# A change to a kernel

A Trainium2 kernel in Tile. Each change is traced through the code before it is run; then its result is given, and at the end why.

## The inputs

From the reference program:

~~~python
kernel_name = 'mk_xattn_ffn_d2_seqx_r2_a0cdf3'
~~~

The reference program's inputs, by name, type and shape:

~~~text
x: float32 [2, 2048, 512]
ctx_1024: float32 [2, 128, 512]
mask_BxS2_bf0: bool [2, 128]
mask_1x1xSxS2_bk0: bool [1, 1, 2048, 128]
L0_xattn_Wq: float32 [512, 1024]
L0_xattn_Wk: float32 [512, 1024]
L0_xattn_Wv: float32 [512, 1024]
L0_xattn_Wo: float32 [1024, 512]
L0_xattn_ln_g: float32 [512]
L0_xattn_ln_b: float32 [512]
L0_ffn_clip_x: float32 [1]
L0_ffn_clip_down: float32 [1]
L0_ffn_w_gate: float32 [1408, 512]
L0_ffn_w_up: float32 [1408, 512]
L0_ffn_w_down: float32 [512, 1408]
L1_xattn_Wq: float32 [512, 512]
L1_xattn_bq: float32 [512]
L1_xattn_Wk: float32 [512, 512]
L1_xattn_bk: float32 [512]
L1_xattn_Wv: float32 [512, 512]
L1_xattn_bv: float32 [512]
L1_xattn_Wo: float32 [512, 512]
L1_xattn_bo: float32 [512]
L1_ffn_Wg: float32 [512, 512]
L1_ffn_bg: float32 [512]
L1_ffn_We: float32 [8, 512, 512]
L1_ffn_be: float32 [8, 512]
~~~

## The kernel

This version passes the check below. Parts that the changes do not touch are left out, as marked.

~~~python
import math
from contextlib import ExitStack
import numpy as np
import concourse.bass as bass
import concourse.tile as tile
from concourse import bass_isa, mybir
from concourse._compat import with_exitstack
from concourse.masks import make_identity
F32 = mybir.dt.float32
BF16 = mybir.dt.bfloat16
I32 = mybir.dt.int32
U32 = mybir.dt.uint32
U8 = mybir.dt.uint8
I8 = mybir.dt.int8
AF = mybir.ActivationFunctionType
ALU = mybir.AluOpType
AX = mybir.AxisListType
PSUM = bass.MemoryType.PSUM
DRAM = bass.MemoryType.DRAM
P = 128
B, S, T, D = 2, 2048, 128, 512
ND = D // P
NT = B * S // P
TPB = S // P
H0, DH0 = 16, 64
E0 = H0 * DH0
NG = H0 // 4
GROK = 30.0
H1, DH1 = 16, 32
I = 1408
NI = I // P
NE = 8
EPS = 1e-5
DX = D + 4
NTA = 22
NJA = NTA - (NE - 1)
NJB = NT - NJA + NE - 1
NOWHERE = float(2**20)
QMAX = 127.0
MAGIC = 12582912.0
MASKED = 1e-9
B0 = 256
NB0 = B0 // P
BF = 512
NBF = BF // P
# ... lines 46 to 48 left out
def two_layers(ctx: ExitStack, tc: tile.TileContext, a, out):
    nc = tc.nc
    x_in = a["x"].rearrange("b (t p) d -> (b t) p d", p=P)
    out_t = out.rearrange("b (t p) d -> (b t) p d", p=P)
    const = ctx.enter_context(tc.tile_pool(name="const", bufs=1))
    xres = ctx.enter_context(tc.tile_pool(name="xres", bufs=1))
    small = ctx.enter_context(tc.tile_pool(name="small", bufs=4))
    dram = ctx.enter_context(tc.tile_pool(name="dram", bufs=1, space=DRAM))
    def load(dst, src):
        nc.sync.dma_start(out=dst, in_=src)
    ident = const.tile([P, P], F32, name="ident")
    make_identity(nc, ident)
    minus_half = const.tile([P, 1], F32, name="minus_half")
    nc.vector.memset(minus_half, -0.5)
    xw = [xres.tile([P, DX], F32, name=f"x{n}") for n in range(NT)]
    xs = [x[:, :D] for x in xw]
    def variance(x):
        st = small.tile([P, nc.vector.BN_STATS_DIM], F32, name="st")
        nc.vector.bn_stats(out=st, in_=x)
        mv = small.tile([P, nc.vector.BN_AGGR_DIM], F32, name="mv")
        nc.vector.bn_aggr(out=mv, in_=st)
        return mv
    def rsqrt_eps(dst, var):
        ve = small.tile([P, 1], F32, name="ve")
        nc.vector.tensor_scalar(ve, var, EPS, None, ALU.add)
        nc.gpsimd.tensor_tensor(dst, ve, minus_half, ALU.pow)
    def center(dst, x, mean, scale):
        nc.vector.tensor_scalar(dst, x, mean, scale, ALU.subtract, ALU.mult)
    def norm(dst, x):
        mv = variance(x)
        r = small.tile([P, 1], F32, name="r")
        rsqrt_eps(r, mv[:, 1:2])
        center(dst, x, mv[:, 0:1], r)
    def transposed(psum, src, n=ND):
        pt = psum.tile([P, n, P], F32, name="pt", tag="m")
        for c in range(n):
            nc.tensor.transpose(pt[:, c, :], src[:, c * P : (c + 1) * P], ident)
        return pt
    ffd = ExitStack()
    ffdp = ffd.enter_context(tc.tile_pool(name="ffd", bufs=1, side="right"))
    wdT = ffdp.tile([P, NI, D], BF16, name="wdT")
    sd = ffdp.tile([P, ND], F32, name="sd")
    sdb = ffdp.tile([P, D], F32, name="sdb")
    hmax = ffdp.tile([P, NT // NBF * NI], F32, name="hmax")
    ffu = ExitStack()
    ffup = ffu.enter_context(tc.tile_pool(name="ffu", bufs=1, side="right"))
    wgT = ffup.tile([P, ND, I], BF16, name="wgT")
    wuT = ffup.tile([P, ND, I], BF16, name="wuT")
    sg = ffup.tile([P, NI], F32, name="sg")
    su = ffup.tile([P, NI], F32, name="su")
    identb = ffup.tile([P, P], BF16, name="identb")
    nc.vector.tensor_copy(identb, ident)
    ones = ffup.tile([P, P], F32, name="ones")
    nc.vector.memset(ones, 1.0)
    mean1 = ffup.tile([P, NT], F32, name="mean1")
    rstd1 = ffup.tile([P, NT], F32, name="rstd1")
    amax1 = ffup.tile([P, NT], F32, name="amax1")
    wqs = [pool.tile([P, 2, 2, D], F32, name=f"wq{i}") for i, pool in enumerate((ffdp, ffup))]
    wk1, wv1 = (w.rearrange("p c o f -> p (c o) f") for w in wqs)
    h_first = wqs[0].rearrange("p c o f -> p (c o f)")[:, : NI * P].rearrange("p (i q) -> p i q", i=NI)
    hi_first = wqs[0].rearrange("p c o f -> p (c o f)")[:, NI * P : NI * P * 5 // 4].bitcast(I8)
    hi_first = hi_first.rearrange("p (i q) -> p i q", i=NI)
    kept = {}
    for name in ("L0_ffn_clip_x", "L0_ffn_clip_down"):
        clip = small.tile([P, 1], F32, name="clip")
        load(clip, a[name].partition_broadcast(P))
        sig = const.tile([P, 1], F32, name=f"kept_{name}")
        nc.scalar.activation(sig, clip, AF.Exp, scale=-1.0)
        nc.vector.tensor_scalar(sig, sig, 1.0, None, ALU.add)
        nc.vector.reciprocal(sig, sig)
        kept[name] = sig
    with ExitStack() as l0:
        w0 = l0.enter_context(tc.tile_pool(name="w0", bufs=1))
        psm = l0.enter_context(tc.tile_pool(name="psm", bufs=2, space=PSUM))
        psq = l0.enter_context(tc.tile_pool(name="psq", bufs=1, space=PSUM))
        pss = l0.enter_context(tc.tile_pool(name="pss", bufs=1, space=PSUM))
        kTe = w0.tile([P, NG, B * T], F32, name="kTe")
        kTo = w0.tile([P, NG, B * T], F32, name="kTo")
        vh = [w0.tile([P, H0, DH0], F32, name=f"vh{b}") for b in range(B)]
        lng = w0.tile([P, ND], F32, name="lng")
        lnb = w0.tile([P, ND], F32, name="lnb")
        pad = w0.tile([P, B], F32, name="pad")
        wo = w0.tile([P, E0 // P, D], F32, name="wo")
        with ExitStack() as kv:
            tmp = kv.enter_context(tc.tile_pool(name="kvtmp", bufs=1))
            cx = [tmp.tile([P, D], F32, name=f"cx{b}") for b in range(B)]
            for b in range(B):
                load(cx[b], a["ctx_1024"][b])
            load(lng, a["L0_xattn_ln_g"].rearrange("(c p) -> p c", p=P))
            load(lnb, a["L0_xattn_ln_b"].rearrange("(c p) -> p c", p=P))
            padu = tmp.tile([P, B], U8, name="padu")
            load(padu, a["mask_pad"].rearrange("b k -> k b"))
            wk = tmp.tile([P, ND, 2, E0 // 2], F32, name="wk")
            load(wk, a["L0_xattn_Wk"].rearrange("(c p) o f -> p c o f", p=P))
            cosk = tmp.tile([P, T], F32, name="cosk")
            sink = tmp.tile([P, T], F32, name="sink")
            load(cosk, a["rope_cos"][:, :T])
            load(sink, a["rope_sin"][:, :T])
            wv = tmp.tile([P, ND, E0], F32, name="wv")
            load(wv, a["L0_xattn_Wv"].rearrange("(c p) f -> p c f", p=P))
            for i, w in enumerate(wqs):
                load(w, a["L0_xattn_Wq"][2 * i * P : 2 * (i + 1) * P].rearrange("(c p) o f -> p c o f", p=P))
            order = [b * TPB + j * NB0 + t for j in range(TPB // NB0) for b in range(B) for t in range(NB0)]
            for n in order[: 2 * NB0]:
                load(xs[n], x_in[n])
            load(wo, a["L0_xattn_Wo"].rearrange("(c p) f -> p c f", p=P))
            for n in order[2 * NB0 :]:
                load(xs[n], x_in[n])
            nc.vector.tensor_scalar(pad, padu, -1e30, None, ALU.mult)
            kvT = tmp.tile([P, ND, B * T], F32, name="kvT")
            for b in range(B):
                cn = tmp.tile([P, D], F32, name=f"cn{b}")
                norm(cn, cx[b])
                pt = transposed(psm, cn)
                for c in range(ND):
                    nc.scalar.activation(
                        kvT[:, c, b * T : (b + 1) * T], pt[:, c, :], AF.Identity,
                        bias=lnb[:, c : c + 1], scale=lng[:, c : c + 1],
                    )
            for g in range(NG):
                pk = psm.tile([P, 2, B * T], F32, name="pk", tag="m")
                for par in range(2):
                    for c in range(ND):
                        nc.tensor.matmul(
                            pk[:, par, :], wk[:, c, par, g * P : (g + 1) * P], kvT[:, c, :],
                            start=(c == 0), stop=(c == ND - 1),
                        )
                for b in range(B):
                    rope(nc, tmp, pk[:, 0, b * T : (b + 1) * T], pk[:, 1, b * T : (b + 1) * T], cosk, sink,
                         kTe[:, g, b * T : (b + 1) * T], kTo[:, g, b * T : (b + 1) * T], T)
            for b in range(B):
                for f in range(E0 // D):
                    pv = psq.tile([P, D], F32, name="pv", tag="pw", bufs=NB0)
                    for c in range(ND):
                        nc.tensor.matmul(
                            pv, kvT[:, c, b * T : (b + 1) * T], wv[:, c, f * D : (f + 1) * D],
                            start=(c == 0), stop=(c == ND - 1),
                        )
                    h = D // DH0
                    nc.scalar.copy(vh[b][:, f * h : (f + 1) * h, :], pv.rearrange("p (h e) -> p h e", e=DH0))
        wtmp = l0.enter_context(tc.tile_pool(name="wtmp", bufs=2))
        mid = l0.enter_context(tc.tile_pool(name="mid", bufs=2))
        def quantised(w, scale):
            cols = w.shape[1]
            am = small.tile([P, 1], F32, name="am")
            nc.vector.tensor_reduce(am, w, AX.X, ALU.max, apply_absolute_value=True)
            nc.vector.tensor_scalar(scale, am, 1.0 / QMAX, None, ALU.mult)
            inv = small.tile([P, 1], F32, name="inv")
            nc.vector.reciprocal(inv, scale)
            nc.vector.tensor_scalar(w, w, inv, MAGIC, ALU.mult, ALU.add)
            wb = wtmp.tile([P, cols], BF16, name=f"wb_{cols}", bufs=2 if cols == D else 1)
            nc.vector.tensor_scalar(wb, w, MAGIC, None, ALU.subtract)
            return wb
        def gate_up_in(name, i):
            w = wtmp.tile([P, D], F32, name="w_in", tag="w_in")
            load(w, a[name][i * P : (i + 1) * P, :])
            return w
        def gate_up(w, dst, scales, i):
            wb = quantised(w, scales[:, i : i + 1])
            def turn():
                pt = psm.tile([P, ND, P], BF16, name="ptb", tag="m")
                for c in range(ND):
                    nc.tensor.transpose(pt[:, c, :], wb[:, c * P : (c + 1) * P], identb)
                nc.scalar.copy(dst[:, :, i * P : (i + 1) * P], pt)
            return turn
        def down_in(j):
            w = wtmp.tile([P, I], F32, name="w_down", tag="w_down", bufs=1)
            load(w, a["L0_ffn_w_down"][j * P : (j + 1) * P, :])
            return w
        def down(w, j):
            wb = quantised(w, sd[:, j : j + 1])
            def turn():
                for i in range(0, NI, 4):
                    n = min(4, NI - i)
                    pt = psm.tile([P, 4, P], BF16, name="ptb", tag="m")
                    for c in range(n):
                        nc.tensor.transpose(pt[:, c, :], wb[:, (i + c) * P : (i + c + 1) * P], identb)
                    nc.scalar.copy(wdT[:, i : i + n, j * P : (j + 1) * P], pt[:, :n, :])
            return turn
        makes = [(gate_up_in, ("L0_ffn_w_gate", i), gate_up, (wgT, sg, i)) for i in range(NI)]
        makes += [(gate_up_in, ("L0_ffn_w_up", i), gate_up, (wuT, su, i)) for i in range(NI)]
        makes += [(down_in, (j,), down, (j,)) for j in range(ND)]
        blocks = [(j, b) for j in range(S // B0) for b in range(B)]
        tiles = [[b * TPB + j * NB0 + t for t in range(NB0)] for j, b in blocks]
        nu = len(blocks) * NG
        tabs, norms, xns, xnTs, ropes, qs, prs, atts, pws = {}, {}, {}, {}, {}, {}, {}, {}, {}
        sc = pss.tile([P, 4, 512], F32, name="sc")
        def normed(k):
            for t, n in enumerate(tiles[k]):
                mv = variance(xs[n])
                ve = small.tile([P, 1], F32, name="ve")
                nc.vector.tensor_scalar(ve, mv[:, 1:2], 1.0 + EPS, EPS * EPS, ALU.mult, ALU.add)
                rr = small.tile([P, 1], F32, name="rr")
                nc.gpsimd.tensor_tensor(rr, ve, minus_half, ALU.pow)
                norms[k, t] = mv, rr
        def centered(k):
            xns[k] = []
            for t, n in enumerate(tiles[k]):
                mv, rr = norms[k, t]
                xn = mid.tile([P, D], F32, name="xn")
                center(xn, xs[n], mv[:, 0:1], rr)
                xns[k].append(xn)
        def turned(k, c0):
            if c0 == 0:
                xnTs[k] = mid.tile([P, ND, B0], F32, name="xnT")
            pt = psm.tile([P, 2, B0], F32, name="pt", tag="m")
            for c in range(2):
                for t, xn in enumerate(xns[k]):
                    nc.tensor.transpose(pt[:, c, t * P : (t + 1) * P], xn[:, (c0 + c) * P : (c0 + c + 1) * P], ident)
            for c in range(2):
                nc.scalar.activation(
                    xnTs[k][:, c0 + c, :], pt[:, c, :], AF.Identity,
                    bias=lnb[:, c0 + c : c0 + c + 1], scale=lng[:, c0 + c : c0 + c + 1],
                )
        def queries(u, par):
            k, g = divmod(u, NG)
            j, b = blocks[k]
            if par == 0:
                if b == 0 and g == 0:
                    tabs[j] = []
                    for name in ("rope_cos", "rope_sin"):
                        tab = mid.tile([P, B0], F32, name=name)
                        load(tab, a[name][:, j * B0 : (j + 1) * B0])
                        tabs[j].append(tab)
                ropes[u] = [mid.tile([P, B0], F32, name=f"rt{i}", bufs=1) for i in range(4)]
            pq, rt = psm.tile([P, B0], F32, name="pq", tag="m"), ropes[u]
            for c in range(ND):
                nc.tensor.matmul(
                    pq, wqs[c // 2][:, c % 2, par, g * P : (g + 1) * P], xnTs[k][:, c, :], start=(c == 0), stop=(c == ND - 1)
                )
            cos, sin = tabs[j]
            if par == 0:
                nc.vector.tensor_tensor(rt[0], pq, cos, ALU.mult)
                nc.vector.tensor_tensor(rt[1], pq, sin, ALU.mult)
                return
            qs[u] = [mid.tile([P, B0], F32, name=f"q{i}") for i in range(2)]
            nc.vector.tensor_tensor(rt[2], pq, sin, ALU.mult)
            nc.gpsimd.tensor_tensor(qs[u][0], rt[0], rt[2], ALU.subtract)
            nc.vector.tensor_tensor(rt[3], pq, cos, ALU.mult)
            nc.gpsimd.tensor_tensor(qs[u][1], rt[3], rt[1], ALU.add)
        def scores(u):
            k, g = divmod(u, NG)
            j, b = blocks[k]
            for par, k_ in ((0, kTe), (1, kTo)):
                for h in range(4):
                    rows = slice(32 * h, 32 * h + 32)
                    nc.tensor.matmul(
                        sc[:, h, :B0], k_[rows, g, b * T : (b + 1) * T], qs[u][par][rows, :],
                        start=(par == 0), stop=(par == 1), tile_position=(32 * h, 0),
                    )
            prs[u] = pr = mid.tile([P, 4, B0], F32, name="pr")
            nc.scalar.activation(pr, sc[:, :, :B0], AF.Tanh, scale=1.0 / (math.sqrt(DH0) * GROK))
            nc.scalar.activation(pr, pr, AF.Exp, bias=pad[:, b : b + 1], scale=GROK)
            if j == 0:
                nc.gpsimd.affine_select(
                    out=pr[:, :, :P], in_=pr[:, :, :P], pattern=[[0, 4], [1, P]],
                    compare_op=ALU.is_ge, fill=0.0, base=0, channel_multiplier=-1,
                )
        def mixed(u):
            k, g = divmod(u, NG)
            b = blocks[k][1]
            atts[u] = mid.tile([P, 2, B0], F32, name="att")
            for at, lhs in enumerate((None, 0, 32)):
                for h in range(4):
                    nc.tensor.matmul(
                        sc[32 * h : 32 * h + 32, at, B0:],
                        ones[:, :32] if lhs is None else vh[b][:, 4 * g + h, lhs : lhs + 32],
                        prs[u][:, h, :], start=True, stop=True, tile_position=(0, 32 * h),
                    )
            rd = mid.tile([P, B0], F32, name="rd", bufs=1)
            nc.vector.reciprocal(rd, sc[:, 0, B0:])
            nc.vector.tensor_tensor(atts[u], sc[:, 1:3, B0:], rd.unsqueeze(1).to_broadcast([P, 2, B0]), ALU.mult)
        def projected(u, t):
            k, g = divmod(u, NG)
            if g == 0:
                pws[k, t] = psq.tile([P, D], F32, name="pw", tag="pw", bufs=NB0)
            pw = pws[k, t]
            for f in range(2):
                nc.tensor.matmul(
                    pw, atts[u][:, f, t * P : (t + 1) * P], wo[:, 2 * g + f, :],
                    start=(g == 0 and f == 0), stop=(g == NG - 1 and f == 1),
                )
        def finished(k, t):
            n = tiles[k][t]
            nc.vector.tensor_tensor(xs[n], xs[n], pws[k, t], ALU.add)
            mv = variance(xs[n])
            nc.vector.tensor_copy(mean1[:, n : n + 1], mv[:, 0:1])
            rsqrt_eps(rstd1[:, n : n + 1], mv[:, 1:2])
        def largest(k, t):
            n = tiles[k][t]
            xn = mid.tile([P, D], F32, name="xn1", bufs=1)
            center(xn, xs[n], mean1[:, n : n + 1], rstd1[:, n : n + 1])
            nc.vector.tensor_reduce(amax1[:, n : n + 1], xn, AX.X, ALU.max, apply_absolute_value=True)
        def steps_along(j):
            dg = wtmp.tile([P, P], F32, name="dg", bufs=1)
            nc.vector.tensor_scalar(dg, ident, sd[:, j : j + 1], None, ALU.mult)
            pd = psm.tile([P, P], F32, name="pdg", tag="m")
            nc.tensor.matmul(pd, ones, dg, start=True, stop=True)
            nc.scalar.copy(sdb[:, j * P : (j + 1) * P], pd)
        turns = {}
        nblk = len(blocks)
        loaded = []
        with tc.manual_schedule(engines={mybir.EngineType.PE, mybir.EngineType.DVE}):
            for k in range(2):
                normed(k)
                centered(k)
                if k == 0:
                    for c in range(0, ND, 2):
                        turned(0, c)
            for u in range(2):
                for par in range(2):
                    queries(u, par)
            for u in range(nu + 2):
                k, g = divmod(u, NG)
                if u < nu:
                    scores(u)
                if u + 2 < nu:
                    queries(u + 2, 0)
                elif 1 < u < nu:
                    projected(u - 2, 0)
                if 0 < u <= nu:
                    mixed(u - 1)
                if u + 2 < nu:
                    queries(u + 2, 1)
                if u > 1:
                    for t in range(0 if u + 2 < nu or u >= nu else 1, NB0):
                        projected(u - 2, t)
                if g < 2 and k + 1 < nblk:
                    turned(k + 1, 2 * g)
                if u in turns:
                    turns[u]()
                if g == 1 and k > 0:
                    for t in range(NB0):
                        finished(k - 1, t)
                    largest(k - 1, 0)
                if g == 2:
                    if k > 0:
                        largest(k - 1, 1)
                    if k + 2 < nblk:
                        normed(k + 2)
                        centered(k + 2)
                if g in (0, NG - 1) and u > 1:
                    if makes and not loaded:
                        load_, args, _, _ = makes[0]
                        loaded.append(load_(*args))
                    elif makes:
                        _, _, make, args = makes.pop(0)
                        turns[u + 1] = make(loaded.pop(), *args)
                        if makes:
                            load_, args, _, _ = makes[0]
                            loaded.append(load_(*args))
                if nu - 5 <= u < nu - 1:
                    steps_along(u - nu + 5)
# ... lines 402 to 404 left out
            largest(nblk - 1, 1)
    sched = ctx.enter_context(ExitStack())
    sched.enter_context(tc.manual_schedule(engines={mybir.EngineType.PE}))
    x_dram = dram.tile([NT * P, DX], F32, name="x_dram")
    h_dram = dram.tile([NT, P, NI, P], F32, name="h_dram")
    l1 = ctx.enter_context(ExitStack())
    w1 = l1.enter_context(tc.tile_pool(name="w1", bufs=1, reuse_waits="tile"))
    at = l1.enter_context(ExitStack())
    wa = at.enter_context(tc.tile_pool(name="wa", bufs=1, reuse_waits="tile"))
    wq1 = wa.tile([P, ND, D], F32, name="wq1")
    wo1 = wa.tile([P, ND, D], F32, name="wo1")
    kT1 = wa.tile([P, ND, B * T], F32, name="kT1")
    v1 = [wa.tile([P, D], F32, name=f"v1_{b}") for b in range(B)]
    wgate = wa.tile([P, ND, D], F32, name="wgate")
    beparts = w1.tile([P, D], BF16, name="beparts")
    sel = w1.tile([P, NE + 1, P], BF16, name="sel")
    bq = wa.tile([P, ND], F32, name="bq")
    bob = wa.tile([P, D], F32, name="bob")
    masks = wa.tile([P, TPB, T], U8, name="masks")
    ones1 = wa.tile([P, DH1], F32, name="ones1")
    def table(shape, pattern, base=0, channel=0, dtype=BF16):
        ti = w1.tile([P, *shape], I32, name="ti", tag="ti")
        nc.gpsimd.iota(ti, pattern=pattern, base=base, channel_multiplier=channel)
        t = w1.tile([P, *shape], dtype, name=f"t{len(tables)}")
        tables.append(t)
        nc.vector.tensor_copy(t, ti)
        return t
# ... lines 432 to 437 left out
    before = w1.tile([P, P], BF16, name="before")
    nc.vector.memset(before, 1.0)
    nc.gpsimd.affine_select(
        out=before, in_=before, pattern=[[1, P]], compare_op=ALU.is_ge, fill=0.0, base=-1, channel_multiplier=-1
    )
    onesb = w1.tile([P, P], BF16, name="onesb")
    nc.vector.memset(onesb, 1.0)
    hot = w1.tile([P, NT, NE], BF16, name="hot")
    cum = w1.tile([P, NT + 1, NE], BF16, name="cum")
    nc.vector.memset(cum[:, 0, :], 0.0)
    def act_step(psum, name, column_maxima):
        m = small.tile([P, 1], F32, name="m")
        nc.vector.tensor_reduce(m, column_maxima, AX.X, ALU.max)
        mb = small.tile([P, P], F32, name="mb", bufs=1)
        nc.vector.tensor_copy(mb, m.to_broadcast([P, P]))
        pm = psum.tile([P, P], F32, name="pm", tag="m")
        nc.tensor.transpose(pm, mb, ident)
        gm = small.tile([P, 1], F32, name="gm")
        nc.vector.tensor_reduce(gm, pm, AX.X, ALU.max)
        step = const.tile([P, 1], F32, name=f"step_{name}")
        nc.vector.tensor_scalar(step, gm, kept[name], 1.0 / QMAX, ALU.mult, ALU.mult)
        inv = const.tile([P, 1], F32, name=f"inv_{name}")
        nc.vector.reciprocal(inv, step)
        return step, inv
    with ExitStack() as up:
        psm = up.enter_context(tc.tile_pool(name="psm_ff", bufs=2, space=PSUM))
        psg = up.enter_context(tc.tile_pool(name="psg_ff", bufs=3, space=PSUM))
        work = up.enter_context(tc.tile_pool(name="ffwork", bufs=3, reuse_waits="tile"))
        kv = up.enter_context(tc.tile_pool(name="kv1", bufs=1, reuse_waits="tile"))
        ctxT = kv.tile([P, ND, B * T], F32, name="ctxT")
        cxs = [kv.tile([P, D], F32, name=f"cx{b}") for b in range(B)]
        bk = kv.tile([P, ND], F32, name="bk")
        bvb = kv.tile([P, D], F32, name="bvb")
        for b in range(B):
            nc.scalar.dma_start(out=cxs[b], in_=a["ctx_1024"][b])
        nc.scalar.dma_start(out=bk, in_=a["L1_xattn_bk"].rearrange("(c p) -> p c", p=P))
        load(bvb, a["L1_xattn_bv"].partition_broadcast(P))
# ... lines 475 to 483 left out
        def keys(f):
            pk = psm.tile([P, B * T], F32, name="pk", tag="m")
            for c in range(ND):
                nc.tensor.matmul(
                    pk, wk1[:, c, f * P : (f + 1) * P], ctxT[:, c, :], start=(c == 0), stop=(c == ND - 1)
                )
            nc.scalar.activation(kT1[:, f, :], pk, AF.Identity, bias=bk[:, f : f + 1])
        def values(b):
            pv = psm.tile([P, D], F32, name="pv", tag="m")
            for c in range(ND):
                nc.tensor.matmul(
                    pv, ctxT[:, c, b * T : (b + 1) * T], wv1[:, c, :], start=(c == 0), stop=(c == ND - 1)
                )
            def rest():
                nc.scalar.copy(v1[b], pv)
                nc.gpsimd.tensor_tensor(v1[b], v1[b], bvb, ALU.add)
            return rest
# ... lines 501 to 505 left out
        rsx = kv.tile([P, NT], F32, name="rsx")
        nc.vector.tensor_scalar(rsx, rstd1, isx, None, ALU.mult)
        gsc = kv.tile([P, NI], F32, name="gsc")
        nc.vector.tensor_scalar(gsc, sg, sx, None, ALU.mult)
        usc = kv.tile([P, NI], F32, name="usc")
        nc.vector.tensor_scalar(usc, su, sx, None, ALU.mult)
        xqs, xqTs = {}, {}
        def quantised_x(n):
            xi = work.tile([P, D], I8, name="xi", bufs=2)
            center(xi, xs[n], mean1[:, n : n + 1], rsx[:, n : n + 1])
            xqs[n] = work.tile([P, D], BF16, name="xq", bufs=4)
            nc.vector.tensor_copy(xqs[n], xi)
        def turned_x(n):
            blk, t = divmod(n, NBF)
            if t == 0:
                xqTs[blk] = work.tile([P, ND, BF], BF16, name="xqT", bufs=2)
            pt = psm.tile([P, ND, P], BF16, name="ptx", tag="m")
            for c in range(ND):
                nc.tensor.transpose(pt[:, c, :], xqs[n][:, c * P : (c + 1) * P], identb)
            nc.scalar.copy(xqTs[blk][:, :, t * P : (t + 1) * P], pt)
# ... lines 526 to 532 left out
        bparts = kv.tile([NE + 1, 3, D], BF16, name="bparts")
        brest = kv.tile([NE + 1, D], F32, name="brest")
# ... lines 535 to 539 left out
        be_dram = dram.tile([3, NE + 1, D], BF16, name="be_dram")
# ... lines 541 to 543 left out
        rowi = kv.tile([P, 1], I32, name="rowi")
        nc.gpsimd.iota(rowi, pattern=[[0, 1]], base=0, channel_multiplier=1)
        nc.vector.tensor_scalar(rowi, rowi, 15, None, ALU.bitwise_and)
        rowf = kv.tile([P, 1], F32, name="rowf")
        nc.vector.tensor_copy(rowf, rowi)
        ei_ = kv.tile([P, NE + 1], I32, name="ei_")
        nc.gpsimd.iota(ei_, pattern=[[1, NE + 1]], base=0, channel_multiplier=0)
        nc.vector.tensor_scalar(sel, ei_.unsqueeze(2).to_broadcast([P, NE + 1, P]), rowf, None, ALU.is_equal)
        for blk in range(NT // NBF):
            for i in range(NI):
                pg = psg.tile([P, BF], F32, name="pg")
                pu = psg.tile([P, BF], F32, name="pu")
# ... lines 556 to 561 left out
                gate = work.tile([P, BF], F32, name="gate")
                nc.scalar.activation(gate, pg, AF.Silu, scale=gsc[:, i : i + 1])
                h = work.tile([P, NBF, P], F32, name="h", bufs=4)
# ... lines 565 to 582 left out
        E = mybir.EngineType
        sched.close()
        sched.enter_context(tc.manual_schedule(engines={E.PE, E.DVE, E.Activation, E.Pool}))
# ... lines 586 to 589 left out
        nc.scalar.activation(hi_first, h_first, AF.Identity, scale=ish)
# ... lines 591 to 593 left out
    psm = l1.enter_context(tc.tile_pool(name="psm_l1", bufs=4, space=PSUM))
    pss = l1.enter_context(tc.tile_pool(name="pss_l1", bufs=1, space=PSUM))
    big = at.enter_context(tc.tile_pool(name="big1", bufs=1))
    mid = at.enter_context(tc.tile_pool(name="mid1", bufs=2))
    dwn = ExitStack()
    work = dwn.enter_context(tc.tile_pool(name="ffdown", bufs=2, side="right", reuse_waits="tile"))
    his, hbs = {0: hi_first}, {}
    def rounded(n):
        if 0 < n < NT:
            h = work.tile([P, NI, P], F32, name="hq", bufs=3)
            load(h, h_dram[n])
            his[n] = work.tile([P, NI, P], I8, name="hi")
            nc.scalar.activation(his[n], h, AF.Identity, scale=ish)
    def widened(n):
        if n < NT:
            hbs[n] = work.tile([P, NI, P], BF16, name="hb")
            nc.vector.tensor_copy(hbs[n], his[n])
    def down(n):
        py = psm.tile([P, D], F32, name="py", tag="m")
        for i in range(NI):
            nc.tensor.matmul(py, hbs[n][:, i, :], wdT[:, i, :], start=(i == 0), stop=(i == NI - 1))
        y = work.tile([P, D], F32, name="y")
        nc.vector.tensor_tensor(y, py, sdb, ALU.mult)
        nc.gpsimd.tensor_tensor(xs[n], xs[n], y, ALU.add)
    xTs, qTs, keeps, ss_, sums, rw_, pTs_, mix, os_ = {}, {}, {}, {}, {}, {}, {}, {}, {}
    xn1s = {}
    def normed(n):
        mv = variance(xs[n])
        r = small.tile([P, 1], F32, name="r")
        rsqrt_eps(r, mv[:, 1:2])
        def rest():
            xn1s[n] = mid.tile([P, D], F32, name="xn1")
            center(xn1s[n], xs[n], mv[:, 0:1], r)
        return rest
    def turned1(n):
        blk, t = divmod(n, NB1)
        if t == 0:
            xTs[blk] = big.tile([P, ND, B1], F32, name="xT1")
        pt = transposed(psm, xn1s[n])
        nc.scalar.copy(xTs[blk][:, :, t * P : (t + 1) * P], pt)
    def queries(blk, fs):
        if blk not in qTs:
            qTs[blk] = mid.tile([P, ND, B1], F32, name="qT1")
        for f in fs:
            pq = psm.tile([P, B1], F32, name="pq", tag="m")
            for c in range(ND):
                nc.tensor.matmul(
                    pq, wq1[:, c, f * P : (f + 1) * P], xTs[blk][:, c, :], start=(c == 0), stop=(c == ND - 1)
                )
            nc.scalar.activation(
                qTs[blk][:, f, :], pq, AF.Identity, bias=bq[:, f : f + 1], scale=1.0 / math.sqrt(DH1)
            )
    def kept_keys(n):
        keeps[n] = mid.tile([P, T], F32, name="keep", bufs=1)
        nc.vector.tensor_scalar(keeps[n], masks[:, n % TPB, :], -1.0, 1.0, ALU.mult, ALU.add)
    def scores(n):
        b, qT, t = n // TPB, qTs[n // NB1], n % NB1
        sc = pss.tile([P, 4, 4, T], F32, name="sc1")
# ... lines 652 to 659 left out
        for half in range(2):
            s = big.tile([P, 8, T], F32, name=f"s1_{half}")
# ... lines 662 to 665 left out
            mx = small.tile([P, 8], F32, name="mx")
            nc.vector.tensor_reduce(mx, s, AX.X, ALU.max, negate=True)
            ss_[n].append((s, mx))
    def exponentials(n):
        sums[n] = small.tile([P, 16], F32, name="sums")
        for half, (s, mx) in enumerate(ss_[n]):
            for h in range(8):
                accum = {} if half else {"accum_out": sums[n][:, h : h + 1]}
                nc.scalar.activation(s[:, h, :], s[:, h, :], AF.Exp, bias=mx[:, h : h + 1], **accum)
    def summed(n):
        nc.vector.tensor_reduce(sums[n][:, 8:], ss_[n][1][0], AX.X, ALU.add)
        rs = small.tile([P, 4, 4], F32, name="rs")
        nc.vector.reciprocal(rs, sums[n].rearrange("p (r c) -> p c r", c=4))
        rw_[n] = mid.tile([P, 4, P], F32, name="rw", bufs=1)
        nc.gpsimd.tensor_copy(
            rw_[n].rearrange("p c (r f) -> p c r f", f=DH1), rs.unsqueeze(3).to_broadcast([P, 4, 4, DH1])
        )
    def turned(n):
        pTs_[n] = pTs = []
        for r in range(4):
            s = ss_[n][r // 2][0][:, 4 * (r % 2) : 4 * (r % 2) + 4, :]
            pt = transposed(psm, s.rearrange("p h k -> p (h k)"))
            nc.scalar.copy(s, pt)
            pTs.append(s)
    def mixed(n):
        b, pTs = n // TPB, pTs_[n]
        pr = psm.tile([P, 4, P], F32, name="pr1", tag="m")
        po = psm.tile([P, 4, P], F32, name="po1", tag="m")
# ... lines 694 to 702 left out
        oT = mid.tile([P, 4, P], F32, name="oT", bufs=1)
        nc.scalar.copy(oT, pr)
        mix[n] = po, oT
    def weighed(n):
        po, oT = mix[n]
        nc.vector.tensor_tensor(oT, po, oT, ALU.mult)
        os_[n] = oT
    def projected(n):
        nc.gpsimd.tensor_tensor(xs[n], xs[n], bob, ALU.add)
        pw = psm.tile([P, D], F32, name="pw1", tag="m")
        for c in range(ND):
            nc.tensor.matmul(pw, os_[n][:, c, :], wo1[:, c, :], start=(c == 0), stop=(c == ND - 1))
        nc.vector.tensor_tensor(xs[n], xs[n], pw, ALU.add)
    xn2, xn2T, pls, picks = {}, {}, {}, {}
    def normed2(n):
        mv = variance(xs[n])
        nc.vector.tensor_copy(xw[n][:, D : D + 1], mv[:, 0:1])
        r = xw[n][:, D + 1 : D + 2]
        rsqrt_eps(r, mv[:, 1:2])
        xn2[n] = mid.tile([P, D], F32, name="xn2", bufs=1)
        return lambda: center(xn2[n], xs[n], mv[:, 0:1], r)
    def turned2(n):
        pt = transposed(psm, xn2[n])
        xn2T[n] = mid.tile([P, ND, P], F32, name="xnT1", bufs=1)
        nc.scalar.copy(xn2T[n], pt)
    def logits(n):
        pl = pls[n] = psm.tile([P, D], F32, name="pl", tag="m")
        nc.tensor.matmul(pl, sel[:, NE, :], beparts, start=True, stop=False)
        for c in range(ND):
            nc.tensor.matmul(pl, xn2T[n][:, c, :], wgate[:, c, :], start=False, stop=(c == ND - 1))
        m8 = small.tile([P, 8], F32, name="m8")
        nc.vector.max(out=m8, in_=pl)
        negm = small.tile([P, 1], F32, name="negm")
        nc.vector.tensor_scalar(negm, m8[:, 0:1], -1.0, None, ALU.mult)
        i8 = small.tile([P, 8], U32, name="i8")
        nc.vector.max_index(out=i8, in_max=m8, in_values=pl)
        picks[n] = negm, i8
    def gated(n):
        negm, i8 = picks[n]
        pe = small.tile([P, 1], F32, name="pe1")
        nc.scalar.activation(pls[n], pls[n], AF.Exp, bias=negm, accum_out=pe)
        ei = small.tile([P, 1], U32, name="ei")
        nc.vector.tensor_scalar(ei, i8[:, 0:1], NE - 1, None, ALU.bitwise_and)
        ef = small.tile([P, 1], F32, name="ef")
# ... lines 747 to 750 left out
        def rest():
            nc.vector.reciprocal(xw[n][:, D + 2 : D + 3], pe)
            nc.sync.dma_start(out=x_dram[n * P : (n + 1) * P, :], in_=xw[n])
        return rest
    def part(n, shape, dtype=F32, at=0):
        size = math.prod(shape)
        v = xw[n][:, at : at + (size * mybir.dt.size(dtype) + 3) // 4]
        if dtype is not F32:
            v = v.bitcast(dtype)[:, :size]
        if len(shape) == 1:
            return v
        names = "abc"[: len(shape)]
        return v.rearrange(f"p ({' '.join(names)}) -> p {' '.join(names)}", **dict(zip(names, shape)))
    def floor_div(dst, src, by, up=0):
        nc.vector.tensor_scalar(dst, src, 1.0 / by, (up - (by - 1) / 2.0) / by, ALU.mult, ALU.add)
        nc.vector.tensor_scalar(dst, dst, MAGIC, MAGIC, ALU.add, ALU.subtract)
    def along(k):
        return part(16, [NE], at=NE * k)
    lim, tile_of = along(0), {}
    def sums_up_to(src, k):
        rows = [along(k), along(k + 1)]
        cur, shift = None, 1
        while shift < NE:
            a_, b_ = (src if cur is None else rows[cur]), rows[0 if cur is None else 1 - cur]
            nc.vector.tensor_copy(b_[:, :shift], a_[:, :shift])
            nc.vector.tensor_tensor(b_[:, shift:], a_[:, shift:], a_[:, : NE - shift], ALU.add)
            cur, shift = (0 if cur is None else 1 - cur), 2 * shift
        return rows[cur]
    def routing(first):
        nt, nj = (NTA, NJA) if first else (NT, NJB)
        hotf = hot[:, :nt, :].rearrange("p n e -> p (n e)")
        prank = psm.tile([P, nt, NE], F32, name="prank", tag="m")
        prf = prank.rearrange("p n e -> p (n e)")
        nc.tensor.matmul(prf, before, hotf, start=True, stop=False)
        nc.tensor.matmul(prf, onesb, cum[:, :nt, :].rearrange("p n e -> p (n e)"), start=False, stop=True)
        pc = psm.tile([P, NE], F32, name="pcnt", tag="m")
# ... lines 787 to 852 left out
        pi = psm.tile([P, 2, nj], F32, name="pid", tag="m")
# ... lines 854 to 865 left out
    NJ = NJA + NJB
    ring = {}
    def gathered(j):
        if j < NJ:
            nc.gpsimd.indirect_dma_start(
                out=xw[j % 6], out_offset=None, in_=x_dram[: (NTA if j < NJA else NT) * P, :],
                in_offset=bass.IndirectOffsetOnAxis(ap=tile_of[j][2], axis=0),
            )
    def centered_x(j):
        if j < NJ:
            x = xw[j % 6]
            center(part(6 + j % 3, [D]), x[:, :D], x[:, D : D + 1], x[:, D + 1 : D + 2])
    def turned_x2(j):
        if j < NJ:
            pt = transposed(psm, part(6 + j % 3, [D]))
            ring[j] = part(9 + j % 3, [ND, P])
            nc.scalar.copy(ring[j], pt)
    def expert(j):
        te, tok, _ = tile_of[j]
        gathered(j + 4)
        turned_x2(j + 1)
        e = nc.tensor.value_load(te, min_val=0, max_val=NE - 1)
        pz = psm.tile([P, D], F32, name="pz", tag="m")
        nc.tensor.matmul(pz, sel[:, bass.ds(e, 1), :], beparts, start=True, stop=False)
        for c in range(ND):
            nc.tensor.matmul(pz, ring[j][:, c, :], we[:, bass.ds(e, 1), c, :], start=False, stop=(c == ND - 1))
        centered_x(j + 2)
        x, acc = xw[j % 6], part(12 + j % 3, [D])
        nc.scalar.activation(acc, pz, AF.Relu, scale=x[:, D + 2 : D + 3])
        nc.vector.tensor_tensor(acc, acc, x[:, :D], ALU.add)
        nc.gpsimd.indirect_dma_start(
            out=out_rows, out_offset=bass.IndirectOffsetOnAxis(ap=tok, axis=0),
            in_=acc, in_offset=None, bounds_check=NT * P - 1, oob_is_err=False,
        )
# ... lines 900 to 904 left out
    for n in range(NT - held):
# ... lines 906 to 911 left out
        if n == NT - held - 6:
            rests = [normed(t) for t in range(NB1)]
        if n == NT - held - 5:
            for t in range(NB1):
                turned1(t)
        if n >= NT - held - 4:
            f = n - NT + held + 4
            queries(0, range(f, f + 1))
        if n == NT - held - 2:
            rests = [normed(NB1 + t) for t in range(NB1)]
        if n == NT - held - 1:
            for t in range(NB1):
# ... lines 924 to 929 left out
    for n in range(NT):
# ... lines 931 to 936 left out
        if ahead:
            queries(blk + 1, fs[:1])
        exponentials(n)
        if n == 0:
# ... lines 941 to 946 left out
        if n + 1 < NT:
            kept_keys(n + 1)
        rest1 = normed((blk + 2) * NB1 + t) if blk + 2 < nblk else None
        if n > 0:
            rest2()
# ... lines 952 to 956 left out
        if ahead:
            queries(blk + 1, fs[1:])
        rest = gated(n - 2) if n > 1 else None
        if n == 0:
            for i in range(NT - held + 2, NT):
# ... lines 962 to 964 left out
            moe = ctx.enter_context(tc.tile_pool(name="moe", bufs=1, side="right"))
            we = moe.tile([P, NE, ND, D], F32, name="we")
            for e in range(NE):
                load(we[:, e], a["L1_ffn_We"][e].rearrange("(c p) f -> p c f", p=P))
        if not ahead:
            expert(n - NT + NB1)
        turned(n)
        if rest:
            rest()
# ... lines 974 to 981 left out
        if route:
            for _ in range(3 if n == NTA + 2 else 2):
                if next(route, route) is route:
                    route = None
# ... lines 986 to 1004 left out
    for j in range(5, NJ):
        for _ in range(1 if j == 5 else 2):
            next(route, None)
        expert(j)
    sched.close()
def rope(nc, pool, pe, po, cos, sin, out_e, out_o, n):
    t = []
    for k, (src, tab) in enumerate(((pe, cos), (po, sin), (po, cos), (pe, sin))):
        t.append(pool.tile([P, n], F32, name=f"rt{k}", bufs=1))
        nc.vector.tensor_tensor(t[k], src, tab, ALU.mult)
    nc.gpsimd.tensor_tensor(out_e, t[0], t[1], ALU.subtract)
    nc.gpsimd.tensor_tensor(out_o, t[2], t[3], ALU.add)
def kernel(**inputs):
    import concourse.bacc as bacc
    from concourse.bass_utils import run_bass_kernel_spmd
    arrays = {k: np.asarray(v) for k, v in inputs.items()}
    arrays["mask_pad"] = arrays.pop("mask_BxS2_bf0")
    arrays["mask_scores"] = arrays.pop("mask_1x1xSxS2_bk0").reshape(S, T)
    for name in ("L0_xattn_Wq", "L0_xattn_Wk"):
        arrays[name] = arrays[name].reshape(D, E0 // 2, 2).transpose(0, 2, 1)
    arrays["L0_xattn_Wo"] = arrays["L0_xattn_Wo"].reshape(NG, 4, 2, 32, D).transpose(0, 2, 1, 3, 4).reshape(E0, D)
    for name in ("Wq", "Wk", "Wv", "Wo"):
        arrays[f"L1_xattn_{name}T"] = arrays.pop(f"L1_xattn_{name}").T
    freq = np.float32(1.0) / np.float32(10000.0) ** (np.arange(0, DH0, 2, dtype=np.float32) / np.float32(DH0))
    angle = np.arange(S, dtype=np.float32)[None, :] * np.tile(freq, 4)[:, None]
    arrays["rope_cos"] = np.cos(angle)
    arrays["rope_sin"] = np.sin(angle)
    nc = bacc.Bacc("TRN2", target_bir_lowering=False, num_devices=1)
    sent, aps = {}, {}
    for name, v in arrays.items():
        v = np.ascontiguousarray(v)
        sent[f"in_{name}"] = v
        aps[name] = nc.dram_tensor(f"in_{name}", v.shape, mybir.dt.from_np(v.dtype), kind="ExternalInput").ap()
    out = nc.dram_tensor("out_x", (B, S, D), F32, kind="ExternalOutput").ap()
    with tile.TileContext(nc) as tc:
        two_layers(tc, aps, out)
    r = run_bass_kernel_spmd(nc, [sent], core_ids=[0])
    return r.results[0]["out_x"]
~~~

## The check

Each version is built for the chip and then run in the instruction-level simulator with its race detector on. The run must end, and the outputs must be finite and agree with the reference within bounds. A version can fail by a data race, a semaphore race, a deadlock, NaN or inf, wrong values, a read of memory that it has not written, or a refusal by the build. The simulator fills memory that was never written with NaN and refuses most reads of bytes that still belong to an earlier tile. Tile gives a tile its slot at its first write; tiles of one tag take their slots in the order in which the code first writes them, while other ready work may be reordered; a deadlock over slots is found when the kernel is built.

## Change 1, to the kernel above

~~~diff
--- before.py
+++ after.py
@@ -108,15 +108,6 @@
     h_first = wqs[0].rearrange("p c o f -> p (c o f)")[:, : NI * P].rearrange("p (i q) -> p i q", i=NI)
     hi_first = wqs[0].rearrange("p c o f -> p (c o f)")[:, NI * P : NI * P * 5 // 4].bitcast(I8)
     hi_first = hi_first.rearrange("p (i q) -> p i q", i=NI)
-    kept = {}
-    for name in ("L0_ffn_clip_x", "L0_ffn_clip_down"):
-        clip = small.tile([P, 1], F32, name="clip")
-        load(clip, a[name].partition_broadcast(P))
-        sig = const.tile([P, 1], F32, name=f"kept_{name}")
-        nc.scalar.activation(sig, clip, AF.Exp, scale=-1.0)
-        nc.vector.tensor_scalar(sig, sig, 1.0, None, ALU.add)
-        nc.vector.reciprocal(sig, sig)
-        kept[name] = sig
     with ExitStack() as l0:
         w0 = l0.enter_context(tc.tile_pool(name="w0", bufs=1))
         psm = l0.enter_context(tc.tile_pool(name="psm", bufs=2, space=PSUM))
@@ -129,63 +120,86 @@
         lnb = w0.tile([P, ND], F32, name="lnb")
         pad = w0.tile([P, B], F32, name="pad")
         wo = w0.tile([P, E0 // P, D], F32, name="wo")
-        with ExitStack() as kv:
-            tmp = kv.enter_context(tc.tile_pool(name="kvtmp", bufs=1))
-            cx = [tmp.tile([P, D], F32, name=f"cx{b}") for b in range(B)]
+        order = [b * TPB + j * NB0 + t for j in range(TPB // NB0) for b in range(B) for t in range(NB0)]
+        homes = order[-23:]
+        cx = [xs[n] for n in homes[16:18]]
+        kvT = [xs[n].rearrange("p (c t) -> p c t", c=2) for n in homes[18:20]]
+        turns_k = [xs[n].rearrange("p (i b t) -> p i b t", i=2, b=B) for n in homes[20:22]]
+        cosk, sink = (xs[homes[22]][:, i * T : (i + 1) * T] for i in range(2))
+        padu = w0.tile([P, B], U8, name="padu")
+        for b in range(B):
+            nc.scalar.dma_start(out=cx[b], in_=a["ctx_1024"][b])
+        nc.scalar.dma_start(out=lng, in_=a["L0_xattn_ln_g"].rearrange("(c p) -> p c", p=P))
+        nc.scalar.dma_start(out=lnb, in_=a["L0_xattn_ln_b"].rearrange("(c p) -> p c", p=P))
+        nc.scalar.dma_start(out=cosk, in_=a["rope_cos"][:, :T])
+        nc.scalar.dma_start(out=sink, in_=a["rope_sin"][:, :T])
+        nc.scalar.dma_start(out=padu, in_=a["mask_pad"].rearrange("b k -> k b"))
+        wk, wv = [], []
+        for g in range(NG):
+            wk.append([])
+            for i in range(2):
+                w = xs[homes[2 * g + i]]
+                load(w, a["L0_xattn_Wk"][g, :, i * D : (i + 1) * D])
+                wk[g].append(w.rearrange("p (c o f) -> p c o f", c=2, o=2))
+        for n in order[:NB0]:
+            load(xs[n], x_in[n])
+        for c in range(ND):
+            wv.append([])
+            for f in range(E0 // D):
+                w = xs[homes[8 + 2 * c + f]]
+                load(w, a["L0_xattn_Wv"][c * P : (c + 1) * P, f * D : (f + 1) * D])
+                wv[c].append(w)
+        for i, w in enumerate(wqs):
+            load(w, a["L0_xattn_Wq"][2 * i * P : 2 * (i + 1) * P].rearrange("(c p) o f -> p c o f", p=P))
+        for n in order[NB0 : 2 * NB0]:
+            load(xs[n], x_in[n])
+        load(wo, a["L0_xattn_Wo"].rearrange("(c p) f -> p c f", p=P))
+        for n in order[2 * NB0 : -23]:
+            load(xs[n], x_in[n])
+        def context():
+            mvs, rs = [], []
             for b in range(B):
-                load(cx[b], a["ctx_1024"][b])
-            load(lng, a["L0_xattn_ln_g"].rearrange("(c p) -> p c", p=P))
-            load(lnb, a["L0_xattn_ln_b"].rearrange("(c p) -> p c", p=P))
-            padu = tmp.tile([P, B], U8, name="padu")
-            load(padu, a["mask_pad"].rearrange("b k -> k b"))
-            wk = tmp.tile([P, ND, 2, E0 // 2], F32, name="wk")
-            load(wk, a["L0_xattn_Wk"].rearrange("(c p) o f -> p c o f", p=P))
-            cosk = tmp.tile([P, T], F32, name="cosk")
-            sink = tmp.tile([P, T], F32, name="sink")
-            load(cosk, a["rope_cos"][:, :T])
-            load(sink, a["rope_sin"][:, :T])
-            wv = tmp.tile([P, ND, E0], F32, name="wv")
-            load(wv, a["L0_xattn_Wv"].rearrange("(c p) f -> p c f", p=P))
-            for i, w in enumerate(wqs):
-                load(w, a["L0_xattn_Wq"][2 * i * P : 2 * (i + 1) * P].rearrange("(c p) o f -> p c o f", p=P))
-            order = [b * TPB + j * NB0 + t for j in range(TPB // NB0) for b in range(B) for t in range(NB0)]
-            for n in order[: 2 * NB0]:
-                load(xs[n], x_in[n])
-            load(wo, a["L0_xattn_Wo"].rearrange("(c p) f -> p c f", p=P))
-            for n in order[2 * NB0 :]:
-                load(xs[n], x_in[n])
-            nc.vector.tensor_scalar(pad, padu, -1e30, None, ALU.mult)
-            kvT = tmp.tile([P, ND, B * T], F32, name="kvT")
+                mvs.append(variance(cx[b]))
+                rs.append(small.tile([P, 1], F32, name="r"))
+                rsqrt_eps(rs[b], mvs[b][:, 1:2])
             for b in range(B):
-                cn = tmp.tile([P, D], F32, name=f"cn{b}")
-                norm(cn, cx[b])
-                pt = transposed(psm, cn)
+                center(cx[b], cx[b], mvs[b][:, 0:1], rs[b])
+            for b in range(B):
+                pt = transposed(psm, cx[b])
                 for c in range(ND):
-                    nc.scalar.activation(
-                        kvT[:, c, b * T : (b + 1) * T], pt[:, c, :], AF.Identity,
-                        bias=lnb[:, c : c + 1], scale=lng[:, c : c + 1],
+                    dst = kvT[c // 2][:, c % 2, b * T : (b + 1) * T]
+                    if b == 0:
+                        nc.scalar.activation(
+                            dst, pt[:, c, :], AF.Identity, bias=lnb[:, c : c + 1], scale=lng[:, c : c + 1]
+                        )
+                    else:
+                        nc.vector.tensor_scalar(
+                            dst, pt[:, c, :], lng[:, c : c + 1], lnb[:, c : c + 1], ALU.mult, ALU.add
+                        )
+        def keys(g):
+            pk = psm.tile([P, 2, B * T], F32, name="pk", tag="m")
+            for par in range(2):
+                for c in range(ND):
+                    nc.tensor.matmul(
+                        pk[:, par, :], wk[g][c // 2][:, c % 2, par, :], kvT[c // 2][:, c % 2, :], start=(c == 0), stop=(c == ND - 1)
                     )
-            for g in range(NG):
-                pk = psm.tile([P, 2, B * T], F32, name="pk", tag="m")
-                for par in range(2):
-                    for c in range(ND):
-                        nc.tensor.matmul(
-                            pk[:, par, :], wk[:, c, par, g * P : (g + 1) * P], kvT[:, c, :],
-                            start=(c == 0), stop=(c == ND - 1),
-                        )
-                for b in range(B):
-                    rope(nc, tmp, pk[:, 0, b * T : (b + 1) * T], pk[:, 1, b * T : (b + 1) * T], cosk, sink,
-                         kTe[:, g, b * T : (b + 1) * T], kTo[:, g, b * T : (b + 1) * T], T)
-            for b in range(B):
-                for f in range(E0 // D):
-                    pv = psq.tile([P, D], F32, name="pv", tag="pw", bufs=NB0)
-                    for c in range(ND):
-                        nc.tensor.matmul(
-                            pv, kvT[:, c, b * T : (b + 1) * T], wv[:, c, f * D : (f + 1) * D],
-                            start=(c == 0), stop=(c == ND - 1),
-                        )
-                    h = D // DH0
-                    nc.scalar.copy(vh[b][:, f * h : (f + 1) * h, :], pv.rearrange("p (h e) -> p h e", e=DH0))
+            t = []
+            for k, (par, tab) in enumerate(((0, cosk), (1, sink), (1, cosk), (0, sink))):
+                t.append(turns_k[k // 2][:, k % 2])
+                nc.vector.tensor_tensor(
+                    t[k], pk[:, par, :].rearrange("p (b k) -> p b k", b=B),
+                    tab.unsqueeze(1).to_broadcast([P, B, T]), ALU.mult,
+                )
+            nc.gpsimd.tensor_tensor(kTe[:, g, :].rearrange("p (b k) -> p b k", b=B), t[0], t[1], ALU.subtract)
+            nc.gpsimd.tensor_tensor(kTo[:, g, :].rearrange("p (b k) -> p b k", b=B), t[2], t[3], ALU.add)
+        def values(b, f):
+            pv = psq.tile([P, D], F32, name="pv", tag="pw", bufs=NB0)
+            for c in range(ND):
+                nc.tensor.matmul(
+                    pv, kvT[c // 2][:, c % 2, b * T : (b + 1) * T], wv[c][f], start=(c == 0), stop=(c == ND - 1)
+                )
+            h = D // DH0
+            nc.scalar.copy(vh[b][:, f * h : (f + 1) * h, :], pv.rearrange("p (h e) -> p h e", e=DH0))
         wtmp = l0.enter_context(tc.tile_pool(name="wtmp", bufs=2))
         mid = l0.enter_context(tc.tile_pool(name="mid", bufs=2))
         def quantised(w, scale):
@@ -346,18 +360,40 @@
             nc.tensor.matmul(pd, ones, dg, start=True, stop=True)
             nc.scalar.copy(sdb[:, j * P : (j + 1) * P], pd)
         turns = {}
+        kept = {}
+        for name in ("L0_ffn_clip_x", "L0_ffn_clip_down"):
+            clip = small.tile([P, 1], F32, name="clip")
+            load(clip, a[name].partition_broadcast(P))
+            sig = const.tile([P, 1], F32, name=f"kept_{name}")
+            nc.scalar.activation(sig, clip, AF.Exp, scale=-1.0)
+            nc.vector.tensor_scalar(sig, sig, 1.0, None, ALU.add)
+            nc.vector.reciprocal(sig, sig)
+            kept[name] = sig
         nblk = len(blocks)
         loaded = []
         with tc.manual_schedule(engines={mybir.EngineType.PE, mybir.EngineType.DVE}):
-            for k in range(2):
-                normed(k)
-                centered(k)
-                if k == 0:
-                    for c in range(0, ND, 2):
-                        turned(0, c)
-            for u in range(2):
-                for par in range(2):
-                    queries(u, par)
+            context()
+            for g in range(NG):
+                keys(g)
+                if g == 1:
+                    normed(0)
+                if g == 2:
+                    centered(0)
+            nc.vector.tensor_scalar(pad, padu, -1e30, None, ALU.mult)
+            for c in range(0, ND, 2):
+                turned(0, c)
+            values(0, 0)
+            values(0, 1)
+            queries(0, 0)
+            values(1, 0)
+            normed(1)
+            queries(0, 1)
+            values(1, 1)
+            for n in homes:
+                load(xs[n], x_in[n])
+            queries(1, 0)
+            centered(1)
+            queries(1, 1)
             for u in range(nu + 2):
                 k, g = divmod(u, NG)
                 if u < nu:
@@ -1007,13 +1043,6 @@
             next(route, None)
         expert(j)
     sched.close()
-def rope(nc, pool, pe, po, cos, sin, out_e, out_o, n):
-    t = []
-    for k, (src, tab) in enumerate(((pe, cos), (po, sin), (po, cos), (pe, sin))):
-        t.append(pool.tile([P, n], F32, name=f"rt{k}", bufs=1))
-        nc.vector.tensor_tensor(t[k], src, tab, ALU.mult)
-    nc.gpsimd.tensor_tensor(out_e, t[0], t[1], ALU.subtract)
-    nc.gpsimd.tensor_tensor(out_o, t[2], t[3], ALU.add)
 def kernel(**inputs):
     import concourse.bacc as bacc
     from concourse.bass_utils import run_bass_kernel_spmd
@@ -1022,6 +1051,9 @@
     arrays["mask_scores"] = arrays.pop("mask_1x1xSxS2_bk0").reshape(S, T)
     for name in ("L0_xattn_Wq", "L0_xattn_Wk"):
         arrays[name] = arrays[name].reshape(D, E0 // 2, 2).transpose(0, 2, 1)
+    arrays["L0_xattn_Wk"] = (
+        arrays["L0_xattn_Wk"].reshape(ND, P, 2, NG, P).transpose(3, 1, 0, 2, 4).reshape(NG, P, 2 * D)
+    )
     arrays["L0_xattn_Wo"] = arrays["L0_xattn_Wo"].reshape(NG, 4, 2, 32, D).transpose(0, 2, 1, 3, 4).reshape(E0, D)
     for name in ("Wq", "Wk", "Wv", "Wo"):
         arrays[f"L1_xattn_{name}T"] = arrays.pop(f"L1_xattn_{name}").T
~~~

### Trace

1. Inventory, in diff order.
- `kept` block: removed before `l0`, re-added after `turns = {}`. It touches the `clip` tag of `small` and the two `kept_*` tiles of `const`.
- Load section: pool `kvtmp` goes. `cx`, `kvT`, `turns_k`, `cosk`, `sink`, `wk` and `wv` become views of `xs[n]` for `n in homes`, and `padu` moves to `w0`.
- Small loads move to `nc.scalar`; x loads are split into `order[:2]`, `[2:4]`, `[4:-23]`, with the rest later.
- `context`, `keys`, `values` replace the inline code; PSUM tags `m` and `pw` as before.
- Prologue: a new interleaving, with the 23 home loads after `values(1, 1)`.
- `rope` is removed; the host layout of `L0_xattn_Wk` becomes (4, 128, 1024).

2. `kept`. Its first printed reader is `act_step`, well after the new place. The tiles and tags are unchanged. The clip loads need no buffer written by the later block, so the DVE operations on `sig` wait only for a DMA and an Exp. The name exists before its use; closed.

3. Do the homes overlap each other or any tile needed early? With NT = 32, `order` is 0,1,16,17,2,3,18,19,4,5,20,21,... and `homes = order[9:]`, so 5,20,21,6,7,.... Index use: `wk` takes 2g+i, that is 0..7; `wv` takes 8+2c+f, that is 8..15; `cx` 16,17; `kvT` 18,19; `turns_k` 20,21; the tables 22. That is 23 distinct tiles. Early x tiles are 0,1 (block 0), 16,17 (block 1) and `order[4:9]` = 2,3,18,19,4; none is a home. Every x index is loaded exactly once as x: 2+2+5+23 = 32.

4. Shapes of the views. `xs[n]` is [128, 512]. `kvT` with c=2 gives t=256 = B*T. `turns_k` with i=2, b=2 gives t=128. `wk` with c=2, o=2 gives f=128. The tables use columns 0:128 and 128:256. All splits lie along the free dimension with the partition stride untouched. The Trainium skill (SBUF page) says an operand takes its partitions from dim 0 alone; every rearranged view keeps `p` first, so none steps partitions later on.

5. Host layout of Wk. After the first loop it is [D, 2, 512]. `reshape(ND, P, 2, NG, P)` is [c, p, o, g, f]; `transpose(3, 1, 0, 2, 4)` is [g, p, c, o, f]; the flat last axis is 4*2*128 = 1024 = 2D. Half i holds c in {2i, 2i+1}. The reader `wk[g][c // 2][:, c % 2, par, :]` for g=2, c=3, par=1 reads half 1, local c 1, o 1: old element (3*128+p, 1, 2*128+f). That equals the old `wk[:, 3, 1, 256:384]`. For g=0, c=0 it is equally direct. Wq keeps its old layout and its old readers.

6. `context`. DVE runs `variance(cx[b])` for both b, then the pow on Pool, then `center(cx[b], cx[b], ...)` in place with output exactly equal to input. The skill's warning (Vector page) concerns partial overlap in two-port mode; here each element is read and written at the same address, so no later source is overwritten. `mv` and `r` use 2 of 4 slots. For b=0, ACT writes lng*x+lnb into columns 0:128 of each 256 part; for b=1, DVE writes `pt*lng+lnb` into 128:256. Every (c, b) of `kvT` is written before `keys`. One PSUM tensor input per DVE instruction, fp32 throughout; legal.

7. PSUM slots of tag `m`, two of them. pt(b=0) takes slot 0, pt(b=1) slot 1, pk(0) slot 0 after the four ACT reads, pk(1) slot 1 after the DVE reads, pk(2), pk(3), then `turned(0, 0)` and `turned(0, 2)`, then the pq tiles. Each wait is for a reader that precedes it in program order on DVE or on ACT. pt and pk are 2 KiB, one bank; the two `par` groups of pk run one after the other, so the second start clears only bits and leaves finished data. Total 2 + 2 + 4 banks = 8, unchanged.

8. Key rotation. k=0: par 0 * cos; k=1: par 1 * sin; k=2: par 1 * cos; k=3: par 0 * sin. t0-t1 is the even part and t2+t3 the odd part, as `rope` had it. Both batches use positions 0..127 through `tab.unsqueeze(1).to_broadcast`. On the second trip DVE rewrites t[0] while Pool may still read it: is that ordered? Both are accesses of the same tracked xs tile, so Tile draws the WAR wait. The last trip, g=3, is alike. Pool touches SBUF only (`turns_k`, `kTe`, `kTo`).

9. `values`. `wv[c][f]` holds rows cP..(c+1)P and columns f*512..; b=1, f=1, c=3 reads homes[15], loaded. `pv` tag `pw` has two slots: (0,0), (0,1), then (1,0) waits for the ACT copy of the first, (1,1) for the second. That copy depends on nothing later. `pw` of `projected(0, t)` follows in the same tag order.

10. Home reloads: can x data overwrite weights too soon? `load(xs[n], x_in[n])` is traced after `keys(3)` and `values(1, 1)`, which hold the last reads of wk, wv, kvT, the tables and `turns_k`; `cx` was last read by the transposes. The destination is the same tile object, so each load gets waits on PE, DVE, Pool and ACT accessors where they exist, and no slot changes hands. Does a view escape that tracking? Each is a slice or rearrangement of `xw[n]`, as `xs` itself is. The first home x reader is `normed(4)` for tiles 4 and 5, at k=2, traced later.

11. Could those waits close a cycle on the sync queue? The loads wait for `values(1, 1)`. On PE it is preceded by `queries(0, 1)`, which needs slots freed by ACT reads of `turned(0, ...)`, and x 0,1 and wq, all loaded before. The rope tables of block 0 are loaded in `queries(0, 0)`, traced before the homes. On DVE, `normed(1)` needs x 16,17, loaded before `wo`. No operation ahead of `values(1, 1)` reads a home's x.

12. Other rings in the prologue. `mv`: 2 in context, 2 in `normed(0)`, then `normed(1)` reuses the first two, freed by `center`. `xn` has two slots: `centered(1)` follows `turned(0, ...)`, whose transposes free them. `rt*` with one slot: u=0 par 0 and par 1 finish before `queries(1, 0)` writes. `norms[0]` is filled at g=1 and read at g=2.

13. `pad`: written after the keys, before `scores(0)`, its first reader, from `padu`, loaded on ACT's queue. `lng` and `lnb` likewise precede `context` as data dependences.

14. Space. The peak had `wtmp` + `mid` where `kvtmp` lay. Main tiles: xres 66,048, ffd 21,872, ffu 41,960, w0 32,808, mid 39,936, wtmp 15,104: 217,728? The parts give 66,048+21,872 = 87,920; +41,960 = 129,880; a check of ffu is needed.

15. Correction of 14: ffu is 22,528+88+256+512+384+8,192 = 31,960, so the sum is 207,728, plus `const` and `small`, about 2 KiB, against about 212,800. The growth is `padu`, 2 bytes padded to 32. `kvtmp`, about 47 KiB, was smaller than the 55,040 of its successors, so its absence raises nothing.

16. Names. The printed code has no other call of `rope`. `keys` and `values` are rebound only in the later `up` block. The left-out lines do not enter this path.

17. Weighing. No fault was found. The riskiest access is the x reload over weights still in use, closed by `for n in homes: load(xs[n], x_in[n])` standing after every reader of the same tiles. The second risk, the regrouped Wk, agrees index by index. The forecast is that the version passes.

Verdict before the run: it passes the check (chance of passing: 89 in 100).

### Result

The version passed the check.

## Why change 1 passed

A near version was refused by the build:

~~~text
ValueError: Not enough space for pool "mid" with 39 kb per partition, max_allocated=0 in MemoryType.SB. There was 26.5 kb per partition left
  Pool allocated at kernel.py:205
  line 1073, in kernel: two_layers(tc, aps, out)
~~~

From that version to this one:

~~~diff
--- before.py
+++ after.py
@@ -121,10 +121,11 @@
         pad = w0.tile([P, B], F32, name="pad")
         wo = w0.tile([P, E0 // P, D], F32, name="wo")
-        tmp = l0.enter_context(tc.tile_pool(name="kvtmp", bufs=1))
-        cx = [tmp.tile([P, D], F32, name=f"cx{b}") for b in range(B)]
-        kvT = tmp.tile([P, ND, B * T], F32, name="kvT")
-        padu = tmp.tile([P, B], U8, name="padu")
-        cosk = tmp.tile([P, T], F32, name="cosk")
-        sink = tmp.tile([P, T], F32, name="sink")
+        order = [b * TPB + j * NB0 + t for j in range(TPB // NB0) for b in range(B) for t in range(NB0)]
+        homes = order[-23:]
+        cx = [xs[n] for n in homes[16:18]]
+        kvT = [xs[n].rearrange("p (c t) -> p c t", c=2) for n in homes[18:20]]
+        turns_k = [xs[n].rearrange("p (i b t) -> p i b t", i=2, b=B) for n in homes[20:22]]
+        cosk, sink = (xs[homes[22]][:, i * T : (i + 1) * T] for i in range(2))
+        padu = w0.tile([P, B], U8, name="padu")
         for b in range(B):
             nc.scalar.dma_start(out=cx[b], in_=a["ctx_1024"][b])
@@ -134,6 +135,4 @@
         nc.scalar.dma_start(out=sink, in_=a["rope_sin"][:, :T])
         nc.scalar.dma_start(out=padu, in_=a["mask_pad"].rearrange("b k -> k b"))
-        order = [b * TPB + j * NB0 + t for j in range(TPB // NB0) for b in range(B) for t in range(NB0)]
-        homes = order[-16:]
         wk, wv = [], []
         for g in range(NG):
@@ -156,5 +155,5 @@
             load(xs[n], x_in[n])
         load(wo, a["L0_xattn_Wo"].rearrange("(c p) f -> p c f", p=P))
-        for n in order[2 * NB0 : -16]:
+        for n in order[2 * NB0 : -23]:
             load(xs[n], x_in[n])
         def context():
@@ -169,5 +168,5 @@
                 pt = transposed(psm, cx[b])
                 for c in range(ND):
-                    dst = kvT[:, c, b * T : (b + 1) * T]
+                    dst = kvT[c // 2][:, c % 2, b * T : (b + 1) * T]
                     if b == 0:
                         nc.scalar.activation(
@@ -183,9 +182,9 @@
                 for c in range(ND):
                     nc.tensor.matmul(
-                        pk[:, par, :], wk[g][c // 2][:, c % 2, par, :], kvT[:, c, :], start=(c == 0), stop=(c == ND - 1)
+                        pk[:, par, :], wk[g][c // 2][:, c % 2, par, :], kvT[c // 2][:, c % 2, :], start=(c == 0), stop=(c == ND - 1)
                     )
             t = []
             for k, (par, tab) in enumerate(((0, cosk), (1, sink), (1, cosk), (0, sink))):
-                t.append(tmp.tile([P, B, T], F32, name=f"rt{k}"))
+                t.append(turns_k[k // 2][:, k % 2])
                 nc.vector.tensor_tensor(
                     t[k], pk[:, par, :].rearrange("p (b k) -> p b k", b=B),
@@ -198,5 +197,5 @@
             for c in range(ND):
                 nc.tensor.matmul(
-                    pv, kvT[:, c, b * T : (b + 1) * T], wv[c][f], start=(c == 0), stop=(c == ND - 1)
+                    pv, kvT[c // 2][:, c % 2, b * T : (b + 1) * T], wv[c][f], start=(c == 0), stop=(c == ND - 1)
                 )
             h = D // DH0
~~~

It holds because the layer-0 key and value scratch now lives inside x tiles that are not yet needed, so no pool for that scratch stays open beside `mid`. The place most easily broken was space. In the near version `tmp = l0.enter_context(tc.tile_pool(name="kvtmp", bufs=1))` was entered on `l0`, so it was still open when `mid` was allocated; the message gives 39 kb wanted and 26.5 kb left. Its `cx`, `kvT`, `padu`, `cosk`, `sink` and four `rt` tiles come to about 13 KiB (4 + 4 + 1 + 4, and 32 bytes for `padu`), more than the 12.5 kb by which `mid` did not fit. In the kernel before the change, `kvtmp` was entered on `kv` and closed before `wtmp` and `mid`.

Here `homes = order[-23:]` adds seven tiles to the sixteen already borrowed: two for `cx`, two for `kvT`, two for `turns_k`, one for the tables. Only `padu` stays, in `w0`. Borrowing is safe because `for n in order[2 * NB0 : -23]:` leaves these tiles out of the early x loads, and `for n in homes:` reloads them after `values(1, 1)`, behind every reader of the same tiles.

The rule, that pools open together must fit together, comes from the message.

On a chip. No chip run of this version is shown, and a pass in the simulator leaves that open.

The trace in hindsight. The forecast was right. Step 10 decided the reuse: reloads come after all readers of the same tile objects. Step 3 recounts correctly: 32 − 9 = 23 homes.

Step 14's "217,728?" is false, as step 15 says; its parts sum to 66,048 + 21,872 + 41,960 + 32,808 + 39,936 + 15,104 = 217,728, but ffu is 31,960, giving 207,728. Step 15 rests "about 2 KiB" for `const` and `small` on an estimate, so its margin was not added up in bytes; the build's acceptance settles that doubt. The margin it implies, about 3 KiB, is too wide: its sums leave out the padding of each tile to 32 bytes (an x tile of 2,064 bytes takes 2,080), and by the message 26.5 kb plus the 13 KiB moved out leave only about half a KiB beyond the 39 kb of `mid`. Step 15's "about 47 KiB" for `kvtmp` is right: `cx` 4, `cn` 4, `wk` 16, `wv` 16, `kvT` 4, tables 1, four `rt` 2 KiB come to 47 KiB.

To carry over. When scratch moves out of a pool that closed early, check which pools are open together at the next allocation; if it is put into tiles of later data, check that their loads are traced after the last reader of the scratch.
